# A change to a kernel

A Trainium2 kernel in raw Bass. Each change is traced through the code before it is run; then its result is given, and at the end why.

## The inputs

From the reference program:

~~~python
kernel_name = 'mk_adaln_ffn_d4_seqx_r8_6ba9fa'
~~~

The reference program's inputs, by name, type and shape:

~~~text
x: float32 [64, 32, 128]
cond_8: float32 [64, 8]
L0_cond_weight: float32 [8, 128, 128]
L0_cond_mask: float32 [128, 128]
L0_cond_bias: float32 [128]
L0_ffn_Wg: float32 [8, 128]
L0_ffn_ln_scale: float32 [8, 128]
L0_ffn_ln_bias: float32 [8, 128]
L0_ffn_W1: float32 [8, 128, 32]
L0_ffn_b1: float32 [8, 32]
L0_ffn_W2: float32 [8, 32, 128]
L0_ffn_b2: float32 [8, 128]
L1_cond_skill_gate: float32 [8, 128, 512]
L1_cond_skill_up: float32 [8, 128, 512]
L1_cond_skill_down: float32 [8, 512, 128]
L1_cond_shared_gate: float32 [128, 512]
L1_cond_shared_up: float32 [128, 512]
L1_cond_shared_down: float32 [512, 128]
L1_ffn_gate_w: float32 [128, 32]
L1_ffn_shared_gate_w: float32 [128, 256]
L1_ffn_shared_up_w: float32 [128, 256]
L1_ffn_shared_down_w: float32 [256, 128]
L1_ffn_routed_gate_w: float32 [32, 128, 256]
L1_ffn_routed_up_w: float32 [32, 128, 256]
L1_ffn_routed_down_w: float32 [32, 256, 128]
L2_cond_W_base: float32 [128, 128]
L2_cond_b_base: float32 [128]
L2_cond_As: float32 [8, 16, 128]
L2_cond_Bs: float32 [8, 128, 16]
L2_ffn_weight: float32 [128, 128]
L2_ffn_ln_gamma: float32 [128]
L2_ffn_ln_beta: float32 [128]
L3_cond_W_up: float32 [8, 256, 128]
L3_cond_b_up: float32 [8, 256]
L3_cond_W_gate: float32 [8, 256, 128]
L3_cond_b_gate: float32 [8, 256]
L3_cond_W_down: float32 [8, 128, 256]
L3_cond_b_down: float32 [8, 128]
L3_ffn_k0: bool [256, 512]
L3_ffn_k1: bool [512, 512]
L3_ffn_k2: bool [512, 128]
L3_ffn_s0: float32 []
L3_ffn_s1: float32 []
L3_ffn_s2: float32 []
~~~

## The kernel

This version passes the check below. Parts that the changes do not touch are left out, as marked.

~~~python
from contextlib import ExitStack
import numpy as np
import concourse.bass as bass
from concourse import mybir
F32 = mybir.dt.float32
F32R = mybir.dt.float32r
BF16 = mybir.dt.bfloat16
# ... lines 8 to 13 stand in the diff
NSEQ, SEQ = 64, 32
NTOK = NSEQ * SEQ
NT = NTOK // P
SPT = P // SEQ
CH = 512
NC = NTOK // CH
TPC = CH // P
E = 8
H0 = 32
I1 = 512
EF, IF = 32, 256
I3 = 256
# ... lines 26 to 29 left out
G1 = worst_groups(2 * NSEQ, E, SPT)
G3 = worst_groups(NSEQ, E, SPT)
GF = NT + EF - 1
# ... lines 33 to 35 left out
W3C = 3 * I3 + 5
RING1, RINGF, RING3, RINGX = 6, 12, 8, 4
MAGIC = 1.5 * 2.0 ** 23
B1, BF = I1 // P, IF // P
UNIT_G1 = NC * B1
UNIT_FS = UNIT_G1 + G1
UNIT_FR = UNIT_FS + NC * BF
UNIT_G3 = UNIT_FR + GF
SINK_G1 = NC
SINK_FS = SINK_G1 + G1
SINK_FR = SINK_FS + NC
SINK_G3 = SINK_FR + GF
def f32_constants():
    p = np.arange(P)[:, None]
    q = np.arange(P)[None, :]
    return {
# ... lines 52 to 54 left out
        "place": np.tile(np.arange(SPT * G1)[None, :], (P, 1)),
        "spill": np.tile(NTOK + SEQ * (np.arange(SPT * G1)[None, :] % (2 * SPT)), (P, 1)),
        "group": np.tile(np.arange(max(G1, GF, G3))[None, :], (P, 1)),
        "steps_seq": np.tile(SPT * np.arange(NSEQ // SPT)[None, :], (P, 1)),
        "rev": np.tile(EF - np.arange(EF)[None, :], (P, 1)),
        "before": (p < q)[:, 0:EF],
        "lane": p,
        "first": p < NSEQ,
        "second": p >= NSEQ,
        "absent": -1000.0 * (p >= NSEQ),
        "inner": np.tile((np.arange(EF * NT)[None, :] % NT != 0), (P, 1)),
# ... lines 66 to 78 left out
    at, where = 0, {}
# ... lines 80 to 99 left out
def at_least(e, sem, value):
    if value > 0:
        e.wait_ge(sem, value)
# ... lines 103 to 114 left out
def chunk(c):
    return slice(c * CH, (c + 1) * CH)
# ... lines 117 to 127 left out
    core = Core()
    core.nc, core.ctx, core.A, core.out = nc, ctx, A, out
    core.where32, core.where16 = where32, where16
    core.S = Signals(nc, ctx)
    memory(core)
    return core
def memory(core):
# ... lines 135 to 140 left out
    def put(name, shape, dt=F32, at=top):
        tensor = nc.alloc_sbuf_tensor_at(name, shape, dt, offset=at[0])
        at[0] += -(-int(np.prod(shape[1:])) * size_of[dt] // 32) * 32
        return tensor
    core.cst = put("cst", [P, sum(n for _, n in core.where32.values())])
    core.csb = put("csb", [P, sum(n for _, n in core.where16.values())], BF16)
    core.xT = put("xT", [P, NTOK])
    core.mixT = put("mixT", [P, NTOK + 2 * P])
    core.small = put("small", [P, 2048])
    core.scratch = put("scratch", [P, 1088])
    core.ints = put("ints", [P, 1024], I32)
    core.hotb1 = put("hotb1", [P, E], BF16)
    core.hotb3 = put("hotb3", [P, E], BF16)
    core.at1 = put("at1", [P, SPT * G1], BF16)
    core.at3 = put("at3", [P, SPT * G3], BF16)
    core.xg = put("xg", [P, RINGX, P])
    core.gated = put("gated", [P, 2, I1])
    core.hid = put("hid", [P, 3, I1])
    core.compared = put("compared", [P, NT * EF])
    core.hotF = put("hotF", [P, NT * EF], BF16)
    core.upto = put("upto", [P, NT * EF], BF16)
    core.shared1 = put("shared1", [P, W1C])
    core.sharedF = put("sharedF", [P, W1F])
    core.adaT = put("adaT", [P, P])
    core.wbT = put("wbT", [P, P])
    core.adbT = put("adbT", [P, P])
    core.bb2 = put("bb2", [P, P])
    core.lng2 = put("lng2", [P, 2])
    core.wraw = put("wraw", [P, P])
    core.wq = put("wq", [P, P])
    core.s3 = put("s3", [P, 3])
    core.w3 = put("w3", [P, RING3, W3C])
    ring, feed = top[0], top[0] + RING1 * W1C * 4
    core.w1 = put("w1", [P, RING1, W1C])
    core.wf = put("wf", [P, RINGF, W1F], at=[ring])
    core.bhi = put("bhi", [P, 2, 4 * CH], F32R, at=[ring])
    core.blo = put("blo", [P, 2, 4 * CH], F32R, at=[ring + 8 * CH * 4])
    assert max(16 * CH * 4, RINGF * W1F * 4) <= RING1 * W1C * 4
    at = [feed]
    core.l0w = put("l0w", [P, (E + 1) * P], at=at)
    core.maskT = core.l0w[:, E * P:]
    core.cond_all = put("cond_all", [P, E * NSEQ], at=at)
    core.scaled = put("scaled", [P, 2, E, CH], at=at)
    core.l0p = put("l0p", [P, L0P], at=at)
    core.w10, core.w20 = core.l0p[:, 0:E * H0], split(core.l0p[:, E * H0:E * H0 + 2 * P], 2)
    core.lnsT, core.wg0, core.b10, core.l0b = (core.l0p[:, L0P - b:L0P - a] for a, b in (
        (E + 3, 3 * E + 3), (3, E + 3), (1, 3), (0, 1)))
    core.b10s = put("b10s", [P, 2], at=at)
    core.w10s = put("w10s", [P, E * H0], at=at)
    core.w10b = put("w10b", [P, E * H0], at=at)
    core.b20 = put("b20", [E, 3 * P], at=at)
    core.b20p = put("b20p", [E, 3 * P], BF16, at=at)
    core.oh0 = put("oh0", [P, NT * E], BF16, at=at)
    core.ohT = put("ohT", [E, NTOK], BF16, at=at)
    core.gated0 = put("gated0", [P, 2, CH], at=at)
    core.h0 = put("h0", [P, 2, 2, CH], at=at)
    core.yT = put("yT", [P, NTOK], at=at)
    core.xhat = put("xhat", [P, NT, P], at=at)
    assert at[0] <= end, (at[0], end)
    at = [feed]
    core.mix_rows = put("mix_rows", [P, NT, P], at=at)
    core.sorted_rows = put("sorted_rows", [P, NT, P], at=at)
    core.sortedT = put("sortedT", [P, NTOK], at=at)
    core.routed = put("routed", [P, NTOK], at=at)
    core.rows2 = put("rows2", [P, NT, P], at=at)
    core.xn = put("xn", [P, NTOK], at=at)
    core.hsT = put("hsT", [P, NC, CH], at=at)
    core.kraw = put("kraw", [P, 2 * F3 + 4 * F3 + 4 * P], U8, at=at)
    core.kf = put("kf", [P, 2 * F3], at=at)
    core.w3a = put("w3a", [P, F3], F32R, at=at)
    core.w3b = put("w3b", [P, 4 * F3], F32R, at=at)
    core.w3d = put("w3d", [P, 4 * P], F32R, at=at)
    assert at[0] <= end, (at[0], end)
# ... lines 214 to 221 stand in the diff
    def dram(name, n):
        return nc.dram_tensor(name, [n, P], F32).ap()
    core.sorted_dram = dram("sorted_dram", NTOK)
    core.routed_dram = dram("routed_dram", NTOK)
    small_tiles(core)
def c32(core, name, rows=P):
    at, n = core.where32[name]
    return core.cst[0:rows, at:at + n]
def c16(core, name, rows=P):
    at, n = core.where16[name]
    return core.csb[0:rows, at:at + n]
def some(core, n):
    core.small_at += n
# ... lines 235 to 243 stand in the diff
    core.wpair, core.hpair, core.hfirst = some(core, 1), some(core, E), some(core, E)
    core.wones, core.atf = core.scratch[:, 0:P], core.scratch[:, P:P + SPT * G1]
    core.route1, core.route3 = Core(), Core()
    for r, groups in ((core.route1, G1), (core.route3, G3)):
        r.groups = groups
        r.hot, r.hotb, r.at = ((core.hpair, core.hotb1, core.at1) if r is core.route1 else
                               (core.hfirst, core.hotb3, core.at3))
        r.upto, r.place = some(core, E), some(core, 1)
        r.src, r.dst, r.first = some_ints(core, SPT * groups), some_ints(core, SPT * groups), some_ints(core, groups)
    core.scale1 = some(core, SPT * G1)
    core.var = [some(core, TPC) for _ in range(2 * NC)]
    core.rstd = [some(core, TPC) for _ in range(2 * NC)]
    core.stats0, core.best0, core.stats2 = some(core, 6 * NT), some(core, NT), some(core, 6 * NT)
    core.bestF, core.score = some(core, NT), some(core, NT)
    core.placeF, core.firstF, core.tileF = some_ints(core, NT), some_ints(core, GF), some_ints(core, GF)
    core.countF, core.beginF, core.pairsF, core.earlierF = (some(core, 1)[0:EF, :] for _ in range(4))
    core.ofpair, core.onehotF = some(core, 4 * P)[0:EF, :], some(core, GF)[0:EF, :]
    core.maskF = some(core, GF)
# ... lines 262 to 267 stand in the diff
    return 2 + E // 2 * (c + 1)
LAYER1_ROUND = 2 + E // 2 * NC
def sync_program(core, e):
    A, S = core.A, core.S
    e.dma_start(core.xT[:, chunk(0)], A["xT"][:, chunk(0)]).then_inc(S["got_xT0"], 16)
# ... lines 273 to 275 left out
    e.dma_start(core.xT[:, chunk(2)], A["xT"][:, chunk(2)]).then_inc(S["got_xT2"], 16)
    e.dma_start(core.cst[:, :], A["cst"]).then_inc(S["got_cst"], 16)
    e.dma_start(core.shared1[:, :], A["w1c"][0]).then_inc(S["got_shared1"], 16)
    for to, of in ((core.adaT[:, :], A["adaT"]), (core.wbT[:, :], A["wbT"]), (core.adbT[:, :], A["adbT"]),
                   (core.bb2[:, :], A["bb2"].partition_broadcast(P)), (core.lng2[:, :], A["lng2"]), (core.wraw[:, :], A["wraw"])):
        e.dma_start(to, of).then_inc(S["got_w2"], 16)
    for i in range(3):
        e.dma_start(core.s3[:, i:i + 1], A[f"s{i}"].partition_broadcast(P)).then_inc(S["got_s3"], 16)
    e.dma_start(core.sharedF[:, :], A["w1f"][0]).then_inc(S["got_sharedF"], 16)
    e.wait_ge(S["route_first"], 1)
# ... lines 286 to 292 stand in the diff
            for name, at, n in (("k0", 0, 2 * F3), ("k1", 2 * F3, 4 * F3), ("k2", 6 * F3, 4 * P)):
                e.dma_start(core.kraw[:, at:at + n], A[name]).then_inc(S["got_k"], 16)
    e.wait_ge(S["route_first"], 2)
    for i in range(RING3):
# ... lines 297 to 308 stand in the diff
    for t in range(NT):
# ... lines 310 to 326 stand in the diff
    e.memset(core.halves, -0.5).then_inc(S["halves"], 1)
    e.wait_ge(S["got_l0p"], 16)
    e.tensor_tensor(split(core.w10s[:, :], E), split(core.w10, E), bc(core.lnsT[:, 0:E], H0), ALU.mult).then_inc(S["w10s"], 1)
    e.tensor_tensor(split(core.w10b[:, :], E), split(core.w10, E), bc(core.lnsT[:, E:2 * E], H0), ALU.mult).then_inc(S["w10b"], 1)
# ... lines 331 to 335 left out
    for g in range(G1):
        if g >= RINGX:
            e.wait_ge(S["gu"], UNIT_G1 + g - RINGX + 1)
        gpsimd_columns(core, e, core.route1, g)
    e.memset(core.routed[:, :], 0.0).then_inc(S["routed_zero"], 1)
    for j in range(NT):
# ... lines 342 to 345 left out
        e.indirect_dma_start(core.sorted_dram, bass.IndirectOffsetOnAxis(core.placeF[:, j:j + 1], 0),
                             core.mix_rows[:, j, :], None).then_inc(S[f"sorted_{j % 4}"], 16)
    e.wait_ge(S["kept_routed"], 16 * NT)
    for c in range(NC):
        for t in range(TPC):
            j = c * TPC + t
            e.indirect_dma_start(core.rows2[:, j, :], None, core.routed_dram,
                                 bass.IndirectOffsetOnAxis(core.placeF[:, j:j + 1], 0)).then_inc(S[f"back_{c}"], 16)
# ... lines 354 to 359 left out
    for i in range(G3):
        e.wait_ge(S["gu"], UNIT_G3 + i - RINGX + 1)
        gpsimd_columns(core, e, core.route3, i)
def gpsimd_power(core, e, n):
# ... lines 364 to 371 stand in the diff
    interleave([(2, tensor_maps(core, e)), (1, tensor_routing(core, e)),
                *((rounds_of(c), tensor_layer0(core, e, c)) for c in range(NC)),
                (LAYER1_ROUND, tensor_mixture1(core, e))])
    tensor_ffn1(core, e)
# ... lines 376 to 382 left out
def tensor_maps(core, e):
    S, bank = core.S, core.bank
    for c in range(NC):
        k = 4 * (c % 2)
        for g in range(E):
            if g == 0:
                at_least(e, S["gelu0"], 2 * (c - 2) + 1)
# ... lines 390 to 394 left out
            elif g % 2:
                yield
        yield
def tensor_routing(core, e):
    S, b = core.S, core.bank[7]
    for _ in range(13):
        yield
    for nth, r in ((1, core.route1), (2, core.route3)):
        W = SPT * r.groups
# ... lines 404 to 417 left out
        made = e.matmul(b[0:1, 160:160 + W], c16(core, "ones")[:, 0:1], r.at[:, :], start=True, stop=True)
# ... lines 419 to 430 left out
def tensor_layer0(core, e, c):
    S, bank = core.S, core.bank
# ... lines 433 to 448 left out
        made = e.matmul(bank[b2][:, t * E:(t + 1) * E], core.yT[:, tile[t]], core.wg0, start=True, stop=True)
    made.then_inc(S["logits0"], 1)
    at_least(e, S["x1"], c - 1)
# ... lines 452 to 460 left out
        made = e.transpose(half[:, block(t)], core.oh0[:, j * E:(j + 1) * E], c16(core, "ident"))
# ... lines 462 to 465 left out
    elif c == 2:
# ... lines 467 to 469 left out
    for h, k, k2 in ((0, b0, b2), (1, b3, b1)):
# ... lines 471 to 475 left out
        elif c == 3:
            yield
            e.wait_ge(S["gelu0"], 2 * c + 1)
        e.matmul(bank[k][:, :], core.w10s[:, block(h)], core.yT[:, chunk(c)], start=True, stop=True).then_inc(S["up0"], 1)
        e.wait_ge(S["ohT"], c + 1)
        e.matmul(bank[k2][:, :], core.csb[0:E, spread + h * P:spread + (h + 1) * P], core.ohT[:, chunk(c)],
# ... lines 482 to 485 left out
    to = bank[b1][:, :]
    for h in range(2):
        e.matmul(to, core.w20[:, h, :], core.h0[:, i, h, :], start=h == 0, stop=False)
    for n in range(3):
        made = e.matmul(to, core.b20p[:, block(n)], core.ohT[:, chunk(c)], start=False, stop=n == 2)
    made.then_inc(S["out0"], 1)
def tensor_first(core, e, n, w, width, xT, wide):
    S, bank = core.S, core.bank
    if wide:
        g, u, at = n % 2, 2 + n % 2, 0
    else:
        g = u = n % 4
        at = width
# ... lines 499 to 501 left out
        made = e.matmul(bank[u][:, at + b * P:at + (b + 1) * P], w[:, width + b * P:width + (b + 1) * P], xT, start=True, stop=True)
    made.then_inc(S["gu"], 1)
def tensor_first_shared(core, e, n, w, b, width, xT):
    S, bank = core.S, core.bank
    e.matmul(bank[n % 2][:, :], w[:, block(b)], xT, start=True, stop=True)
    e.matmul(bank[2 + n % 2][:, :], w[:, width + b * P:width + (b + 1) * P], xT, start=True, stop=True).then_inc(S["gu"], 1)
def tensor_mixture1(core, e):
    S, bank = core.S, core.bank
    def first_products(n):
# ... lines 511 to 513 left out
        elif n == 1:
            e.wait_ge(S["x1"], 3)
        at_least(e, S["hid"], n - 1)
        if n < UNIT_G1:
            c, b = divmod(n, B1)
            e.wait_ge(S["x1"], c + 1)
            tensor_first_shared(core, e, n, core.shared1, b, I1, core.xT[:, chunk(c)])
        else:
            g = n - UNIT_G1
# ... lines 523 to 525 left out
    def second_products(n):
        e.wait_ge(S["hid"], n + 1)
        if n < UNIT_G1:
            c, b = divmod(n, B1)
            if b == 0:
                if c == 0:
                    e.wait_ge(S["yT"], 4)
                elif c == 1:
                    e.wait_ge(S["x1"], 4)
                at_least(e, S["sink"], c - 1)
            e.matmul(bank[4 + c % 2][:, :], core.shared1[:, 2 * I1 + b * P:2 * I1 + (b + 1) * P], core.hid[:, n % 3, :],
                     start=b == 0, stop=b == B1 - 1).then_inc(S["down"], 1)
        else:
            g = n - UNIT_G1
            s = SINK_G1 + g
            e.wait_ge(S["sink"], s - 1)
            for b in range(B1):
# ... lines 543 to 553 stand in the diff
    def first_products(n):
        e.wait_ge(S["hid"], n - 1)
        c, b = divmod(n - UNIT_FS, BF)
        if n == UNIT_FS:
            e.wait_ge(S["got_sharedF"], 16)
        tensor_first_shared(core, e, n, core.sharedF, b, IF, core.mixT[:, chunk(c)])
    def second_products(n):
        c, b = divmod(n - UNIT_FS, BF)
        if b == 0:
            e.wait_ge(S["sink"], SINK_FS + c - 1)
            if c == 1:
                e.wait_ge(S["totals_read"], 1)
        e.wait_ge(S["hid"], n + 1)
        e.matmul(bank[4 + c % 2][:, :], core.sharedF[:, 2 * IF + b * P:2 * IF + (b + 1) * P], core.hid[:, n % 3, :],
                 start=b == 0, stop=b == BF - 1).then_inc(S["down"], 1)
    def turn_mixture(c):
        if c == 0:
            e.wait_ge(S["prepared2_read"], 1)
        at_least(e, S["mix_rows"], c)
        transposes(core, e, 7, lambda t: core.mixT[:, block(c * TPC + t)]).then_inc(S["mix_turned"], 1)
    e.wait_ge(S["sink"], SINK_FS)
    for j in range(NT):
        h, at = divmod(j, NT // 2)
        made = e.matmul(bank[6 - h][:, at * EF:(at + 1) * EF], core.mixT[:, block(j)], core.gate_w, start=True, stop=True)
        if at == NT // 2 - 1:
            made.then_inc(S["logitsF"], 1)
    first_products(UNIT_FS)
    turn_mixture(0)
    first_products(UNIT_FS + 1)
    second_products(UNIT_FS)
    e.wait_ge(S["uptoF"], 1)
    last = split(core.upto[:, :], EF)[:, :, NT - 1]
    e.matmul(bank[6][:, :], c16(core, "not_before"), core.hotF[:, :], start=True, stop=False)
    e.matmul(bank[6][:, :], c16(core, "ones"), core.upto[:, :], start=False, stop=True)
    e.matmul(bank[5][:, 0:EF], c16(core, "ones"), last, start=True, stop=True)
    e.matmul(bank[5][0:EF, 64:65], last, c16(core, "ones")[:, 0:1], start=True, stop=True).then_inc(S["countedF"], 1)
    first_products(UNIT_FS + 2)
    e.wait_ge(S["countF"], 1)
    e.matmul(bank[5][0:EF, 65:66], c32(core, "before", EF), core.countF, start=True, stop=True).then_inc(S["begunF"], 1)
    second_products(UNIT_FS + 1)
    turn_mixture(1)
    first_products(UNIT_FS + 3)
    e.wait_ge(S["pairsF"], 1)
    e.matmul(bank[5][0:EF, 66:67], c32(core, "before", EF), core.pairsF, start=True, stop=True).then_inc(S["earlierF"], 1)
    second_products(UNIT_FS + 2)
    turn_mixture(2)
    first_products(UNIT_FS + 4)
    second_products(UNIT_FS + 3)
# ... lines 602 to 605 left out
        made = e.matmul(bank[6][:, 64 * k:64 * k + GF], core.ofpair[:, block(k)], core.onehotF, start=True, stop=True)
    made.then_inc(S["pairs"], 1)
    for n in range(UNIT_FS + 5, UNIT_FR):
        first_products(n)
        second_products(n - 1)
    second_products(UNIT_FR - 1)
    def turn(t):
        if t == 0:
            e.wait_ge(S["pairs_read"], 1)
        elif t == 1:
            e.wait_ge(S["mix_rows"], NC)
        e.wait_ge(S[f"got_sorted_{t // TPC}"], 16)
        at_least(e, S["sortedT"], t - 1)
        e.transpose(bank[6 + t % 2][:, 0:P], core.sorted_rows[:, t, :], c32(core, "ident")).then_inc(S["sorted_turned"], 1)
    def first_pair(p):
        n = UNIT_FR + p
# ... lines 622 to 628 stand in the diff
        e.wait_ge(S["sink"], s - 1)
        e.wait_ge(S["hid"], n + 1)
        for b in range(BF):
            made = e.matmul(bank[4 + s % 2][:, 0:P], core.hid[:, n % 3, block(b)], core.wf[:, p % RINGF, 2 * IF + b * P:2 * IF + (b + 1) * P],
                            start=b == 0, stop=b == BF - 1)
        made.then_inc(S["down"], 1)
# ... lines 635 to 643 left out
def tensor_layer2(core, e):
    S, bank = core.S, core.bank
# ... lines 646 to 650 left out
    for c in range(NC):
# ... lines 652 to 654 left out
        e.matmul(bank[c][:, :], core.wq[:, :], core.xn[:, chunk(c)], start=True, stop=True).then_inc(S["quantised"], 1)
def tensor_chunk2(core, e, c):
    S, bank = core.S, core.bank
# ... lines 658 to 666 left out
    e.matmul(bank[b1][:, :], core.adaT[:, :], core.xT[:, chunk(c)], start=True, stop=True).then_inc(S["lowered"], 1)
# ... lines 668 to 670 left out
    for t in range(TPC):
        to = bank[b0][:, block(t)]
        e.matmul(to, core.xT[:, tile[t]], core.wbT[:, :], start=True, stop=False)
        made = e.matmul(to, core.hsT[:, c, block(t)], core.adbT[:, :], start=False, stop=True)
# ... lines 675 to 680 left out
def tensor_mixture3(core, e):
    S, bank = core.S, core.bank
    def first_products(i):
        n = UNIT_G3 + i
        if i == 0:
            e.wait_ge(S["x3"], NC)
        e.wait_ge(S["hid"], n - 3)
        e.wait_ge(S[f"got_w3_{i % RING3}"], 16 * (i // RING3 + 1))
# ... lines 689 to 699 stand in the diff
        if i < G3:
            first_products(i)
        if 0 <= i - 2 < G3:
            second_products(i - 2)
def ffn3_order():
    for f in range(4):
        yield "first", 0, f
    for c in range(NC):
        for f in range(4):
            yield "second", c, f
            for g in ((0, 1), (2,), (3,), ())[f]:
                if c + 1 < NC:
                    yield "first", c + 1, g
# ... lines 713 to 718 left out
PLACE3 = {step: n + 1 for n, step in enumerate(s for s in ffn3_order() if s[0] in ("first", "second"))}
def tensor_ffn3(core, e):
    S, bank = core.S, core.bank
    for what, c, f in ffn3_order():
        if what == "third":
            at_least(e, S["turned4"], c - 1)
            e.wait_ge(S["evicted3"], PLACE3["second", c, 3])
            for x in range(8):
                f, half = divmod(x, 2)
                made = e.matmul(bank[6 + c % 2][:, :], core.w3d[:, block(f)], (core.bhi, core.blo)[half][:, c % 2, chunk(f)],
# ... lines 729 to 731 left out
        if what == "turn":
            e.wait_ge(S["x4"], c + 1)
            transposes(core, e, 6 + c % 2, lambda t: core.xT[:, block(c * TPC + t)]).then_inc(S["x4_turned"], 1)
            continue
        n = PLACE3[what, c, f]
        k = n % 6
        at_least(e, S["evicted3"], n - 6)
# ... lines 739 to 745 stand in the diff
            e.wait_ge(S["evicted3"], PLACE3["first", c, 3])
            for x in range(8):
                b, half = divmod(x, 2)
                made = e.matmul(bank[k][:, :], core.w3b[:, b * F3 + f * P:b * F3 + (f + 1) * P],
                                (core.ahi, core.alo)[half][:, c % 2, chunk(b)], start=x == 0, stop=x == 7)
        made.then_inc(S["made3"], 1)
def scalar_program(core, e):
    A, S = core.A, core.S
    e.dma_start(core.l0w[:, :], A["l0w"]).then_inc(S["got_l0w"], 16)
    e.dma_start(core.l0p[:, :], A["l0p"]).then_inc(S["got_l0p"], 16)
    e.dma_start(core.xT[:, chunk(1)], A["xT"][:, chunk(1)]).then_inc(S["got_xT1"], 16)
    e.dma_start(core.xT[:, chunk(3)], A["xT"][:, chunk(3)]).then_inc(S["got_xT3"], 16)
# ... lines 758 to 768 left out
def scalar_maps(core, e):
    S = core.S
    for c in range(NC):
# ... lines 772 to 776 left out
        e.activation(core.yT[:, chunk(c)], core.bank[4 * (c % 2)][:, :], ACT.Identity, bias=core.l0b[:, 0:1],
# ... lines 778 to 780 left out
    S = core.S
# ... lines 782 to 785 left out
    e.activation(core.ex, core.cond2, ACT.Exp, bias=core.minus1, scale=1.0).then_inc(S["ex"], 1)
def scalar_layer0(core, e, c):
    S, bank = core.S, core.bank
# ... lines 789 to 793 left out
    e.activation(core.ohT[:, chunk(c)], bank[b2][0:E, 0:CH // 2].bitcast(BF16), ACT.Copy).then_inc(S["ohT"], 1)
    e.wait_ge(S["xhat_turned"], c + 1)
    e.activation(core.yT[:, chunk(c)], bank[b3][:, :], ACT.Copy).then_inc(S["xh_turned"], 1)
    yield
    for h, k in ((0, b0 if c < 3 else b3), (1, b3)):
# ... lines 799 to 802 left out
        at_least(e, S["h0"], 2 * c + h - 1)
# ... lines 804 to 806 left out
def scalar_gate(core, e, n, width, func, k):
    S = core.S
    at_least(e, S["hid"], n - 1)
    e.wait_ge(S["gu"], n + 1)
    e.activation(core.gated[:, n % 2, 0:width], core.bank[k][:, 0:width], func).then_inc(S["gated"], 1)
def scalar_mixture1(core, e):
    for n in range(UNIT_FS):
        scalar_gate(core, e, n, CH, ACT.Gelu_apprx_tanh, n % 2)
        yield
def scalar_ffn1(core, e):
    S, bank = core.S, core.bank
    def rows_of_mixture(c):
# ... lines 819 to 821 left out
        for t in range(TPC):
            j = c * TPC + t
            made = e.activation(core.mix_rows[:, j, :], bank[7][:, block(t)], ACT.Copy, scale=core.score[:, j:j + 1])
        made.then_inc(S["mix_rows"], 1)
    scalar_gate(core, e, UNIT_FS, CH, ACT.Silu, UNIT_FS % 2)
    e.wait_ge(S["hotF"], 2)
    e.activation(core.score, core.bestF, ACT.Sigmoid).then_inc(S["score"], 1)
    for m in range(1, NC * BF):
        if m <= NC:
            rows_of_mixture(m - 1)
        scalar_gate(core, e, UNIT_FS + m, CH, ACT.Silu, (UNIT_FS + m) % 2)
    def tile(t):
        e.wait_ge(S["sorted_turned"], t + 1)
        e.activation(core.sortedT[:, block(t)], bank[6 + t % 2][:, 0:P], ACT.Copy).then_inc(S["sortedT"], 1)
# ... lines 836 to 843 left out
def scalar_chunk2(core, e, c):
    S, bank = core.S, core.bank
# ... lines 846 to 850 left out
    e.activation(core.xn[:, chunk(c)], bank[2 * c + 1][:, :], ACT.Identity, bias=core.lng2[:, 1:2],
                 scale=core.lng2[:, 0:1]).then_inc(S["xnT"], 1)
    yield
def scalar_mixture3(core, e):
    S, bank = core.S, core.bank
    def gate(i):
        n = UNIT_G3 + i
        e.wait_ge(S["hid"], n - 1)
        e.wait_ge(S["gu"], n + 1)
        for b in range(I3 // P):
# ... lines 861 to 885 stand in the diff
            e.wait_ge(S["x4_turned"], c + 1)
            e.activation(core.x_out[:, c * TPC:(c + 1) * TPC, :], split(bank[6 + c % 2][:, :], TPC), ACT.Copy).then_inc(S["turned4"], 1)
            continue
        n = PLACE3[what, c, f]
        e.wait_ge(S["made3"], n)
        if what == "first":
            if c >= 2:
                e.wait_ge(S["made3"], PLACE3["second", c - 2, 3])
            e.activation(core.ahi[:, c % 2, chunk(f)], bank[n % 6][:, :], ACT.Relu).then_inc(S["high3"], 1)
        else:
            if c >= 2:
                e.wait_ge(S["third3"], c - 1)
            e.activation(core.bhi[:, c % 2, chunk(f)], bank[n % 6][:, :], ACT.Relu).then_inc(S["high3"], 1)
# ... lines 899 to 907 left out
def first_max(core, e, step, logits, m, n, best, tmp, hot, done=None):
# ... lines 909 to 921 left out
    made = e.tensor_tensor(hot, tmp, bc(top, n), ALU.is_equal)
# ... lines 923 to 927 left out
def mean_var(core, e, step, stats, n, index, eps):
# ... lines 929 to 932 left out
    b = step(e.tensor_tensor(apart, v[:, 1, :], v[:, 4, :], ALU.subtract))
# ... lines 934 to 943 left out
def bf16_parts(e, step, x, parts, rest, done):
# ... lines 945 to 947 left out
    s = step(e.tensor_tensor(rest[:, 0:n], x, parts[:, 0:n], ALU.subtract))
# ... lines 949 to 951 left out
    s = step(e.tensor_tensor(rest[:, n:2 * n], rest[:, 0:n], parts[:, n:2 * n], ALU.subtract))
    e.wait_ge(step.sem, s)
    e.tensor_copy(parts[:, 2 * n:3 * n], rest[:, n:2 * n]).then_inc(done, 1)
def vector_scalings(core, e):
    S, nseq = core.S, CH // SEQ
    for c in range(NC):
        for g in range(E):
# ... lines 959 to 965 left out
            if g == 0:
                e.wait_ge(S[f"got_xT{c}"], 16)
                at_least(e, S["mapped"], c - 1)
            e.tensor_tensor(split(core.scaled[:, c % 2, g, :], nseq), split(core.xT[:, chunk(c)], nseq),
                            bc(core.cond_all[:, g * NSEQ + c * nseq:g * NSEQ + (c + 1) * nseq], SEQ), ALU.mult).then_inc(S["scaled"], 1)
            if g % 2:
                yield
def vector_choose(core, e, step):
    S, cond = core.S, core.cond2
# ... lines 975 to 1013 left out
    first, second = c32(core, "first"), c32(core, "second")
# ... lines 1015 to 1022 left out
def vector_route(core, e, step, nth, r):
    S, groups, b = core.S, r.groups, core.bank[7]
    W = SPT * groups
# ... lines 1026 to 1030 left out
    pair, high, to = (core.scratch[0:1, 624 + k * SPT * G1:624 + k * SPT * G1 + W] for k in range(3))
# ... lines 1032 to 1041 left out
    s = step(e.tensor_tensor(start, r.upto, ngroups, ALU.subtract))
    e.wait_ge(step.sem, s)
    s = step(e.scalar_tensor_tensor(pos, start, float(SPT), b[:, 0:E], ALU.mult, ALU.add))
# ... lines 1045 to 1065 left out
    e.tensor_scalar(r.first[0:1, :], expert, float(P if nth == 1 else 0), None, ALU.add).then_inc(S["route_first"], 1)
# ... lines 1067 to 1073 left out
    s = step(e.tensor_scalar(high, pair, float(NSEQ), -float(NSEQ), ALU.is_ge, ALU.mult))
    e.wait_ge(step.sem, s)
    s = step(e.tensor_tensor(high, high, pair, ALU.add))
    e.wait_ge(step.sem, s)
    e.tensor_scalar(r.src[0:1, :], high, float(SEQ), None, ALU.mult).then_inc(S["route_src"], 1)
    s = step(e.scalar_tensor_tensor(to, high, float(SEQ), spill, ALU.mult, ALU.subtract))
    yield
    e.wait_ge(step.sem, s)
    e.tensor_tensor(to, to, b[0:1, 160:160 + W], ALU.mult).then_inc(S["route_read"], 1)
    e.wait_ge(S["route_read"], nth)
    e.tensor_tensor(r.dst[0:1, :], to, spill, ALU.add).then_inc(S["route_dst"], 1)
    yield
def vector_routing(core, e, step):
    yield from vector_choose(core, e, step)
    yield from vector_route(core, e, step, 1, core.route1)
    for _ in range(6):
        yield
    yield from vector_route(core, e, step, 2, core.route3)
    yield from vector_prepare2(core, e, step)
def vector_prepare2(core, e, step):
    S, b = core.S, core.bank[7]
# ... lines 1095 to 1110 left out
    s = step(e.tensor_scalar(core.wq[:, :], core.wq[:, :], MAGIC, -1.0, ALU.subtract, ALU.max))
    e.wait_ge(step.sem, s)
    e.tensor_scalar(core.wq[:, :], core.wq[:, :], 1.0, None, ALU.min).then_inc(S["wq"], 1)
def vector_layer0(core, e, step, c):
    S, bank = core.S, core.bank
# ... lines 1116 to 1134 left out
        made = e.tensor_scalar(core.xhat[:, tiles[t], :], bank[b1][:, block(t)], minus[:, t:t + 1], core.rstd[c][:, t:t + 1],
                               ALU.add, ALU.mult)
# ... lines 1137 to 1140 left out
    for h, k2 in ((0, b2), (1, b1)):
        if c == 3 and h == 1:
            yield
        at_least(e, S["out0"], c - 1)
# ... lines 1145 to 1149 left out
    e.tensor_tensor(core.xT[:, chunk(c)], core.xT[:, chunk(c)], bank[b1][:, :], ALU.add).then_inc(S["x1"], 1)
def vector_hidden(core, e, n, width, up):
    S = core.S
    at_least(e, S["down"], n - 2)
    e.wait_ge(S["gated"], n + 1)
    e.tensor_tensor(core.hid[:, n % 3, 0:width], core.gated[:, n % 2, 0:width], up, ALU.mult).then_inc(S["hid"], 1)
def vector_mixture1(core, e, step):
    S, bank, r = core.S, core.bank, core.route1
    def sink_chunk(c):
        e.wait_ge(S["down"], B1 * (c + 1))
        e.tensor_copy(core.mixT[:, chunk(c)], bank[4 + c % 2][:, :]).then_inc(S["sink"], 1)
    def sink_group(g):
# ... lines 1162 to 1182 stand in the diff
    S, bank = core.S, core.bank
    HT, hot = NT // 2, split(core.hotF[:, :], EF)
    def hidden(m):
        n = UNIT_FS + m
        vector_hidden(core, e, n, CH, bank[2 + n % 2][:, :])
    def sink_chunk(c):
        e.wait_ge(S["down"], UNIT_FS + BF * (c + 1))
        e.tensor_tensor(core.xT[:, chunk(c)], core.xT[:, chunk(c)], bank[4 + c % 2][:, :], ALU.add).then_inc(S["sink"], 1)
    for h in range(2):
        tiles, cols = slice(h * HT, (h + 1) * HT), slice(h * HT * EF, (h + 1) * HT * EF)
        e.wait_ge(S["logitsF"], h + 1)
        run(first_max(core, e, step, split(bank[6 - h][:, 0:HT * EF], HT), HT, EF, core.bestF[:, tiles],
# ... lines 1195 to 1199 left out
    total, begin, place = some(core, EF), some(core, EF), some(core, NT)
    s = step(e.tensor_copy(total, bank[5][:, 0:EF]))
    e.tensor_copy(core.countF, bank[5][0:EF, 64:65]).then_inc(S["countF"], 1)
    e.wait_ge(step.sem, s)
    s = step(e.tensor_tensor_scan(begin, c32(core, "ones")[:, 0:EF], total, 0.0, ALU.mult, ALU.add))
    e.wait_ge(step.sem, s)
    s = step(e.tensor_tensor(begin, begin, total, ALU.subtract))
    def places(h):
        tiles = slice(h * HT, (h + 1) * HT)
        tmp = split(core.compared[:, :], EF)[:, :, tiles]
        e.wait_ge(step.sem, step.n)
        s = step(e.tensor_tensor(tmp, split(bank[6][:, :], EF)[:, :, tiles], bc(begin, HT), ALU.add))
# ... lines 1212 to 1220 left out
    first, last, any_ = (some(core, 1)[0:EF, :] for _ in range(3))
    floor = -0.498
    e.wait_ge(S["begunF"], 1)
    s = step(e.tensor_copy(core.beginF, bank[5][0:EF, 65:66]))
    e.wait_ge(step.sem, s)
    a = step(e.tensor_scalar(first, core.beginF, 1.0 / P, floor, ALU.mult, ALU.add))
# ... lines 1227 to 1230 left out
    a = step(e.tensor_scalar(first, first, MAGIC, None, ALU.add))
# ... lines 1232 to 1234 left out
    a = step(e.tensor_scalar(first, first, MAGIC, None, ALU.subtract))
    e.wait_ge(step.sem, b)
    b = step(e.tensor_scalar(last, last, MAGIC, 1.0, ALU.subtract, ALU.add))
    c = step(e.tensor_scalar(any_, core.countF, 0.5, None, ALU.is_ge))
    e.wait_ge(step.sem, b)
    b = step(e.tensor_tensor(last, last, first, ALU.subtract))
# ... lines 1241 to 1244 left out
    s = step(e.tensor_copy(core.earlierF, bank[5][0:EF, 66:67]))
    e.wait_ge(step.sem, s)
    e.wait_ge(S["pairsF"], 1)
    apart, upto, end = (some(core, 1)[0:EF, :] for _ in range(3))
    past, group = some(core, GF)[0:EF, :], c32(core, "group", EF)[:, 0:GF]
    a = step(e.tensor_tensor(upto, core.earlierF, core.pairsF, ALU.add))
    b = step(e.tensor_tensor(apart, first, core.earlierF, ALU.subtract))
# ... lines 1252 to 1255 left out
    for k, v in enumerate((c32(core, "lane", EF), apart, core.beginF, end)):
        step(e.tensor_scalar(core.ofpair[:, block(k)], c32(core, "ones", EF), v, None, ALU.mult))
    e.wait_ge(step.sem, a)
    e.scalar_tensor_tensor(core.onehotF, group, core.earlierF, past, ALU.is_ge, ALU.subtract).then_inc(S["ofpair"], 1)
    e.tensor_copy(some(core, 1)[0:EF, :], core.earlierF).then_inc(S["totals_read"], 1)
# ... lines 1261 to 1266 left out
    tile, tok, low = (some(core, GF) for _ in range(3))
    e.tensor_scalar(core.firstF, of[0], float(P), float(P), ALU.mult, ALU.add).then_inc(S["firstF"], 1)
# ... lines 1269 to 1272 left out
    step(e.tensor_copy(core.tileF, tile))
    s = step(e.tensor_scalar(tok, tile, c32(core, "lane"), None, ALU.add))
    e.wait_ge(step.sem, s)
    s = step(e.tensor_tensor(low, tok, of[2], ALU.is_ge))
# ... lines 1277 to 1279 left out
    e.tensor_tensor(core.maskF, low, tok, ALU.mult).then_inc(S["pairs_read"], 1)
# ... lines 1281 to 1283 left out
    hidden(7)
    sink_chunk(3)
    def sink_pair(p):
        n, s = UNIT_FR + p, SINK_FR + p
# ... lines 1288 to 1294 stand in the diff
        e.scalar_tensor_tensor(to, bank[4 + s % 2][:, 0:P], core.maskF[:, p:p + 1], to, ALU.mult, ALU.add).then_inc(S["sink"], 1)
    for p in range(GF + 2):
        if p < GF:
            n = UNIT_FR + p
# ... lines 1299 to 1301 left out
def vector_layer2(core, e, step):
    S, bank = core.S, core.bank
# ... lines 1304 to 1311 left out
    most = float(np.float32(128.0 - 1e-5)) / 128.0
    step(e.tensor_scalar(core.most, bank[6][:, 0:1], most, None, ALU.mult))
    s = step(e.tensor_scalar(core.least, bank[6][:, 0:1], -most, None, ALU.mult))
    e.wait_ge(step.sem, s)
    def clipped(c):
        part = core.xn[:, chunk(c)]
        e.tensor_scalar(part, part, core.most, core.least, ALU.min, ALU.max).then_inc(S["clipped"], 1)
    def added(c):
        e.wait_ge(S["quantised"], c + 1)
        e.scalar_tensor_tensor(core.xT[:, chunk(c)], bank[c][:, :], core.beta, core.xT[:, chunk(c)], ALU.mult, ALU.add).then_inc(S["x3"], 1)
# ... lines 1322 to 1326 left out
def vector_chunk2(core, e, step, c, peak):
    S, bank = core.S, core.bank
    b0, b1, nseq = 2 * c, 2 * c + 1, CH // SEQ
# ... lines 1330 to 1332 left out
    e.tensor_tensor(core.xT[:, chunk(c)], core.xT[:, chunk(c)], bank[b0][:, :], ALU.add).then_inc(S["x2"], 1)
# ... lines 1334 to 1338 left out
    e.tensor_tensor(split(core.hsT[:, c, :], nseq), split(bank[b1][:, :], nseq), bc(core.wx[:, c * nseq:(c + 1) * nseq], SEQ),
# ... lines 1340 to 1354 left out
        made = e.tensor_scalar(tile, tile, minus[:, t:t + 1], core.rstd[NC + c][:, t:t + 1], ALU.add, ALU.mult)
# ... lines 1356 to 1360 left out
    step(e.tensor_reduce(peak[:, c:c + 1], core.xn[:, chunk(c)], AX_X, ALU.max, apply_absolute_value=True))
def vector_signs(core, e, step):
    S, kf, s3 = core.S, core.kf, core.s3
# ... lines 1364 to 1383 left out
    step(e.tensor_tensor(core.w3a[:, :], kf[:, 0:F3], kf[:, F3:2 * F3], ALU.subtract))
# ... lines 1385 to 1390 left out
def vector_mixture3(core, e, step):
    S, bank = core.S, core.bank
    def hidden(i):
        n = UNIT_G3 + i
        e.wait_ge(S["down"], n - 2)
        e.wait_ge(S["gated"], n + 1)
        for b in range(I3 // P):
            made = e.scalar_tensor_tensor(core.hid[:, n % 3, block(b)], bank[n % 4][:, I3 + b * P:I3 + (b + 1) * P],
# ... lines 1399 to 1421 stand in the diff
            e.wait_ge(S["third3"], c + 1)
            e.scalar_tensor_tensor(core.xT[:, chunk(c)], bank[6 + c % 2][:, :], core.last_scale, core.xT[:, chunk(c)],
                                   ALU.mult, ALU.add).then_inc(S["x4"], 1)
            continue
        n = PLACE3[what, c, f]
        e.wait_ge(S["high3"], n)
        high, low = (core.ahi, core.alo) if what == "first" else (core.bhi, core.blo)
        e.scalar_tensor_tensor(low[:, c % 2, chunk(f)], bank[n % 6][:, :], 0.0, high[:, c % 2, chunk(f)].bitcast(F32),
                               ALU.max, ALU.subtract).then_inc(S["evicted3"], 1)
def build(nc, A, out, where32, where16):
    with ExitStack() as ctx:
        core = start(nc, ctx, A, out, where32, where16)
# ... lines 1434 to 1439 left out
def laid_out(x):
# ... lines 1441 to 1448 left out
    tokens = get("x").reshape(NTOK, P)
    cond = get("cond_8")
    arrays = {
# ... lines 1452 to 1462 left out
        "w1c": np.concatenate([np.concatenate([get("L1_cond_shared_" + n)[None], get("L1_cond_skill_" + n)])
                               if n != "down" else
                               side(np.concatenate([get("L1_cond_shared_down")[None], get("L1_cond_skill_down")]))
                               for n in ("gate", "up", "down")], 2),
        "w1f": np.concatenate([np.concatenate([get(f"L1_ffn_shared_{n}_w")[None], get(f"L1_ffn_routed_{n}_w")])
                               if n != "down" else
                               side(np.concatenate([get("L1_ffn_shared_down_w")[None], get("L1_ffn_routed_down_w")]))
                               for n in ("gate", "up", "down")], 2),
        "w3c": np.concatenate([turned(get("L3_cond_W_up")), turned(get("L3_cond_W_gate")),
                               side(turned(get("L3_cond_W_down"))),
                               *(turned(get("L3_cond_b_" + n).reshape(E, -1, P)) for n in ("up", "gate", "down"))], 2),
# ... lines 1474 to 1478 left out
def kernel(**inputs):
# ... lines 1480 to 1485 left out
    out = nc.dram_tensor("out_x", (NTOK, P), F32, kind="ExternalOutput").ap()
    build(nc, A, out, where32, where16)
    result = run_bass_kernel_spmd(nc, [{f"in_{n}": a for n, a in arrays.items()}], core_ids=[0]).results[0]["out_x"]
    return result.reshape(NSEQ, SEQ, P)
~~~

## The check

Each version is built for the chip and then run in the instruction-level simulator with its race detector on. The run must end, and the outputs must be finite and agree with the reference within bounds. A version can fail by a data race, a semaphore race, a deadlock, NaN or inf, wrong values, a read of memory that it has not written, or a refusal by the build. The simulator fills memory that was never written with NaN and refuses most reads of bytes that still belong to an earlier tile.

## Change 1, to the kernel above

~~~diff
--- before.py
+++ after.py
@@ -8,6 +8,7 @@
 I32 = mybir.dt.int32
 U8 = mybir.dt.uint8
 ALU = mybir.AluOpType
+ENGINE = mybir.EngineType
 ACT = mybir.ActivationFunctionType
 AX_X = mybir.AxisListType.X
 P = 128
@@ -214,8 +215,9 @@
     at = [feed]
     core.ahi = put("ahi", [P, 2, 4 * CH], F32R, at=at)
     core.alo = put("alo", [P, 2, 4 * CH], F32R, at=at)
-    core.uhi = put("uhi", [P, NTOK + 2 * P], F32R, at=at)
-    core.ulo = put("ulo", [P, NTOK + 2 * P], F32R, at=at)
+    core.uhi = put("uhi", [P, NTOK], F32R, at=at)
+    core.ulo = put("ulo", [P, NTOK], F32R, at=at)
+    core.uT = core.mixT
     core.x_out = split(core.mixT[:, 0:NTOK], NT)
     core.bank = [core.ctx.enter_context(nc.psum_tensor(f"bank{i}", [P, CH], F32)) for i in range(8)]
     core.small_at = core.ints_at = 0
@@ -235,9 +237,10 @@
     assert core.small_at <= core.small.shape[1], core.small_at
     return core.small[:, core.small_at - n:core.small_at]
 def some_ints(core, n):
-    core.ints_at += n
+    at = core.ints_at
+    core.ints_at += -(-n // 4) * 4
     assert core.ints_at <= core.ints.shape[1], core.ints_at
-    return core.ints[:, core.ints_at - n:core.ints_at]
+    return core.ints[:, at:at + n]
 def small_tiles(core):
     core.cond2, core.condT, core.gate_w, core.halves = some(core, E), some(core, NSEQ), some(core, EF), some(core, NT)
     core.minus1, core.ex = some(core, 1), some(core, E)
@@ -262,6 +265,10 @@
     core.absw, core.wx, core.top2, core.top_row = some(core, 1), some(core, NSEQ), some(core, 1), some(core, 1)
     core.beta, core.most, core.least = some(core, 1), some(core, 1), some(core, 1)
     core.last_scale = some(core, 1)
+def entries(core, engine, table, first, n, most):
+    return core.nc.values_load_multi_w_load_instructions(
+        table[0:1, first:first + n], engines=(engine,), min_val=0, max_val=most,
+        skip_runtime_bounds_check_because="the routing makes these entries with minima and maxima")[1]
 def uses(slot, n, ring):
     return (n - slot + ring - 1) // ring
 def rounds_of(c):
@@ -286,7 +293,7 @@
     for g in range(G1):
         if g >= RING1:
             e.wait_ge(S["down"], UNIT_G1 + g - RING1 + 1)
-        row = e.value_load(core.route1.first[0:1, g:g + 1], min_val=0, max_val=E * P)
+        row, = entries(core, ENGINE.SP, core.route1.first, g, 1, E * P)
         e.dma_start(core.w1[:, g % RING1, :], rows_of(A["w1c"])[bass.ds(row, P), :]).then_inc(S[f"got_w1_{g % RING1}"], 16)
         if g == RING1:
             e.wait_ge(S["x1"], NC)
@@ -297,12 +304,14 @@
         sync_third(core, e, i)
     e.wait_ge(S["firstF"], 1)
     e.wait_ge(S["down"], UNIT_FS)
-    for p in range(RINGF):
+    for p in range(4):
         sync_pair(core, e, p)
     for j in range(4):
         e.wait_ge(S[f"sorted_{j}"], 16 * NT // 4)
     for c in range(NC):
         e.dma_start(core.sorted_rows[:, c * TPC:(c + 1) * TPC, :], tiles_of(core.sorted_dram[c * CH:(c + 1) * CH])).then_inc(S[f"got_sorted_{c}"], 16)
+    for p in range(4, RINGF):
+        sync_pair(core, e, p)
     for p in range(RINGF, GF):
         e.wait_ge(S["down"], UNIT_FR + p - RINGF + 1)
         sync_pair(core, e, p)
@@ -310,17 +319,17 @@
         e.wait_ge(S["sink"], SINK_FR + t + EF)
         e.dma_start(core.routed_dram[t * P:(t + 1) * P], core.routed[:, block(t)]).then_inc(S["kept_routed"], 16)
     for i in range(RING3, G3):
-        e.wait_ge(S["sink"], SINK_G3 + i - RING3 + 1)
+        e.wait_ge(S[f"sink3_{i % 2}"], (i - RING3) // 2 + 1)
         sync_third(core, e, i)
     for c in range(NC):
         e.wait_ge(S["turned4"], c + 1)
         e.dma_start(tiles_of(core.out)[:, c * TPC:(c + 1) * TPC, :], core.x_out[:, c * TPC:(c + 1) * TPC, :]).then_inc(S["stored"], 16)
     e.wait_ge(S["stored"], 16 * NC)
 def sync_pair(core, e, p):
-    row = e.value_load(core.firstF[0:1, p:p + 1], min_val=P, max_val=EF * P)
+    row, = entries(core, ENGINE.SP, core.firstF, p, 1, EF * P)
     e.dma_start(core.wf[:, p % RINGF, :], rows_of(core.A["w1f"])[bass.ds(row, P), :]).then_inc(core.S[f"got_wf_{p % RINGF}"], 16)
 def sync_third(core, e, i):
-    row = e.value_load(core.route3.first[0:1, i:i + 1], min_val=0, max_val=(E - 1) * P)
+    row, = entries(core, ENGINE.SP, core.route3.first, i, 1, (E - 1) * P)
     e.dma_start(core.w3[:, i % RING3, :], rows_of(core.A["w3c"])[bass.ds(row, P), :]).then_inc(core.S[f"got_w3_{i % RING3}"], 16)
 def gpsimd_program(core, e):
     S = core.S
@@ -364,8 +373,7 @@
     e.wait_ge(core.S["var"], n + 1)
     e.tensor_tensor(core.rstd[n], core.var[n], core.halves[:, 0:TPC], ALU.pow).then_inc(core.S["rstd"], 1)
 def gpsimd_columns(core, e, r, g):
-    for s in range(SPT):
-        at = e.value_load(r.src[0:1, SPT * g + s:SPT * g + s + 1], min_val=0, max_val=NTOK - SEQ)
+    for s, at in enumerate(entries(core, ENGINE.Pool, r.src, SPT * g, SPT, NTOK - SEQ)):
         made = e.tensor_copy(core.xg[:, g % RINGX, s * SEQ:(s + 1) * SEQ], core.xT[:, bass.ds(at, SEQ)])
     made.then_inc(core.S["xg"], 1)
 def tensor_program(core, e):
@@ -543,11 +551,13 @@
                 made = e.matmul(bank[4 + s % 2][:, 0:P], core.w1[:, g % RING1, 2 * I1 + b * P:2 * I1 + (b + 1) * P],
                                 core.hid[:, n % 3, block(b)], start=b == 0, stop=b == B1 - 1)
             made.then_inc(S["down"], 1)
-    for n in range(UNIT_FS + 1):
+    for n in range(UNIT_FS + 2):
         if n < UNIT_FS:
             first_products(n)
-        if n >= 1:
+        if 1 <= n <= UNIT_G1:
             second_products(n - 1)
+        elif n >= UNIT_G1 + 2:
+            second_products(n - 2)
         yield
 def tensor_ffn1(core, e):
     S, bank = core.S, core.bank
@@ -622,7 +632,7 @@
         e.wait_ge(S[f"got_wf_{p % RINGF}"], 16 * (p // RINGF + 1))
         e.wait_ge(S["hid"], n - 1 if p < 2 else n - 3)
         e.wait_ge(S["sortedT"], min(p + 1, NT))
-        at = e.value_load(core.tileF[0:1, p:p + 1], min_val=0, max_val=NTOK - P)
+        at, = entries(core, ENGINE.PE, core.tileF, p, 1, NTOK - P)
         tensor_first(core, e, n, core.wf[:, p % RINGF, :], IF, core.sortedT[:, bass.ds(at, P)], False)
     def second_pair(p):
         n, s = UNIT_FR + p, SINK_FR + p
@@ -689,11 +699,11 @@
         e.wait_ge(S["xg"], G1 + i + 1)
         tensor_first(core, e, n, core.w3[:, i % RING3, :], I3, core.xg[:, i % RINGX, :], False)
     def second_products(i):
-        n, s = UNIT_G3 + i, SINK_G3 + i
-        e.wait_ge(S["sink"], s - 1)
+        n = UNIT_G3 + i
+        at_least(e, S[f"sink3_{i % 2}"], i // 2 - 1)
         e.wait_ge(S["hid"], n + 1)
         for b in range(I3 // P):
-            made = e.matmul(bank[4 + s % 2][:, 0:P], core.w3[:, i % RING3, 2 * I3 + b * P:2 * I3 + (b + 1) * P],
+            made = e.matmul(bank[4 + i % 4][:, 0:P], core.w3[:, i % RING3, 2 * I3 + b * P:2 * I3 + (b + 1) * P],
                             core.hid[:, n % 3, block(b)], start=b == 0, stop=b == I3 // P - 1)
         made.then_inc(S["down"], 1)
     for i in range(G3 + 2):
@@ -739,7 +749,7 @@
         if what == "first":
             if c == 0 and f == 0:
                 e.wait_ge(S["signs"], 1)
-                e.wait_ge(S["sink"], SINK_G3 + G3)
+            e.wait_ge(S["u_low"], c + 1)
             for x in range(2):
                 made = e.matmul(bank[k][:, :], core.w3a[:, block(f)], (core.uhi, core.ulo)[x][:, chunk(c)], start=x == 0, stop=x == 1)
         else:
@@ -861,25 +871,32 @@
             made = e.activation(core.gated[:, n % 2, block(b)], bank[n % 4][:, block(b)], ACT.Silu,
                                 bias=core.w3[:, i % RING3, 3 * I3 + b:3 * I3 + b + 1], scale=1.0)
         made.then_inc(S["gated"], 1)
-    def high(i):
-        n, s = UNIT_G3 + i, SINK_G3 + i
+    def sink(i):
+        n = UNIT_G3 + i
         if i == 0:
             e.wait_ge(S["route_dst"], 2)
+        at = entries(core, ENGINE.Activation, core.route3.dst, SPT * i, SPT, NTOK + 2 * P - SEQ)
         e.wait_ge(S["down"], n + 1)
-        e.wait_ge(S["sink"], s - 1)
         for q in range(SPT):
-            at = e.value_load(core.route3.dst[0:1, SPT * i + q:SPT * i + q + 1], min_val=0, max_val=NTOK + 2 * P - SEQ)
-            made = e.activation(core.uhi[:, bass.ds(at, SEQ)], bank[4 + s % 2][:, q * SEQ:(q + 1) * SEQ], ACT.Identity,
+            made = e.activation(core.uT[:, bass.ds(at[q], SEQ)], bank[4 + i % 4][:, q * SEQ:(q + 1) * SEQ], ACT.Identity,
                                 bias=core.w3[:, i % RING3, W3C - 1:W3C], scale=1.0)
-        made.then_inc(S["high"], 1)
+        made.then_inc(S["sink3_0"], 1)
     for i in range(G3 + 2):
         if i < G3:
             gate(i)
-        if 0 <= i - 2 < G3:
-            high(i - 2)
+        if 0 <= i - 2 < G3 and i % 2 == 0:
+            sink(i - 2)
 def scalar_ffn3(core, e):
     S, bank = core.S, core.bank
+    def high_half(c):
+        if c == 0:
+            e.wait_ge(S["sink3_0"], (G3 + 1) // 2)
+            e.wait_ge(S["sink3_1"], G3 // 2)
+        e.activation(core.uhi[:, chunk(c)], core.uT[:, chunk(c)], ACT.Copy).then_inc(S["u_high"], 1)
+    high_half(0)
     for what, c, f in ffn3_order():
+        if (what, f) == ("second", 0) and c + 1 < NC:
+            high_half(c + 1)
         if what == "third":
             continue
         if what == "turn":
@@ -1162,21 +1179,21 @@
         s = SINK_G1 + g
         if g == 0:
             e.wait_ge(S["route_dst"], 1)
+        at = entries(core, ENGINE.DVE, r.dst, SPT * g, SPT, NTOK + 2 * P - SEQ)
         e.wait_ge(S["down"], UNIT_G1 + g + 1)
         e.wait_ge(S["sink"], s)
         for q in range(SPT):
             slot = SPT * g + q
-            at = e.value_load(r.dst[0:1, slot:slot + 1], min_val=0, max_val=NTOK + 2 * P - SEQ)
-            to = core.mixT[:, bass.ds(at, SEQ)]
+            to = core.mixT[:, bass.ds(at[q], SEQ)]
             made = e.scalar_tensor_tensor(to, bank[4 + s % 2][:, q * SEQ:(q + 1) * SEQ], core.scale1[:, slot:slot + 1], to, ALU.mult, ALU.add)
         made.then_inc(S["sink"], 1)
     e.memset(core.mixT[:, NTOK:], 0.0)
-    for n in range(UNIT_FS + 1):
+    for n in range(UNIT_FS + 2):
         if n < UNIT_FS:
             vector_hidden(core, e, n, CH, bank[2 + n % 2][:, :])
-        if n - 1 >= UNIT_G1:
-            sink_group(n - 1 - UNIT_G1)
-        elif n and n % B1 == 0:
+        if n >= UNIT_G1 + 2:
+            sink_group(n - 2 - UNIT_G1)
+        elif n and n <= UNIT_G1 and n % B1 == 0:
             sink_chunk(n // B1 - 1)
         yield
 def vector_ffn1(core, e, step):
@@ -1288,7 +1305,7 @@
         if p == 0:
             e.wait_ge(S["routed_zero"], 1)
             e.wait_ge(S["pairs_read"], 1)
-        at = e.value_load(core.tileF[0:1, p:p + 1], min_val=0, max_val=NTOK - P)
+        at, = entries(core, ENGINE.DVE, core.tileF, p, 1, NTOK - P)
         to = core.routed[:, bass.ds(at, P)]
         e.wait_ge(S["down"], n + 1)
         e.wait_ge(S["sink"], s)
@@ -1399,23 +1416,29 @@
                                           core.w3[:, i % RING3, 3 * I3 + 2 + b:3 * I3 + 3 + b], core.gated[:, n % 2, block(b)],
                                           ALU.add, ALU.mult)
         made.then_inc(S["hid"], 1)
-    def low(i):
-        s = SINK_G3 + i
-        e.wait_ge(S["high"], i + 1)
+    def sink(i):
+        n = UNIT_G3 + i
+        at = entries(core, ENGINE.DVE, core.route3.dst, SPT * i, SPT, NTOK + 2 * P - SEQ)
+        e.wait_ge(S["down"], n + 1)
         for q in range(SPT):
-            at = e.value_load(core.route3.dst[0:1, SPT * i + q:SPT * i + q + 1], min_val=0, max_val=NTOK + 2 * P - SEQ)
-            made = e.scalar_tensor_tensor(core.ulo[:, bass.ds(at, SEQ)], bank[4 + s % 2][:, q * SEQ:(q + 1) * SEQ],
-                                          core.w3[:, i % RING3, W3C - 1:W3C], core.uhi[:, bass.ds(at, SEQ)].bitcast(F32),
-                                          ALU.add, ALU.subtract)
-        made.then_inc(S["sink"], 1)
+            made = e.tensor_scalar(core.uT[:, bass.ds(at[q], SEQ)], bank[4 + i % 4][:, q * SEQ:(q + 1) * SEQ],
+                                   core.w3[:, i % RING3, W3C - 1:W3C], None, ALU.add)
+        made.then_inc(S["sink3_1"], 1)
     for i in range(G3 + 2):
         if i < G3:
             hidden(i)
-        if 0 <= i - 2 < G3:
-            low(i - 2)
+        if 0 <= i - 2 < G3 and i % 2:
+            sink(i - 2)
 def vector_ffn3(core, e):
     S, bank = core.S, core.bank
+    def low_half(c):
+        e.wait_ge(S["u_high"], c + 1)
+        e.tensor_tensor(core.ulo[:, chunk(c)], core.uT[:, chunk(c)], core.uhi[:, chunk(c)].bitcast(F32),
+                        ALU.subtract).then_inc(S["u_low"], 1)
+    low_half(0)
     for what, c, f in ffn3_order():
+        if (what, f) == ("second", 0) and c + 1 < NC:
+            low_half(c + 1)
         if what == "turn":
             continue
         if what == "third":
~~~

### Trace

1. Hunks in order.
 - `ENGINE = mybir.EngineType` is added.
 - `uhi`, `ulo` shrink from NTOK+2P to NTOK columns; `core.uT = core.mixT`.
 - `some_ints` rounds each start up to four entries.
 - `entries` wraps a multi-value register load; it replaces `value_load` on SP, Pool, PE, Activation and DVE.
 - Sync: `sync_pair` 0..3, then the sorted rows, then pairs 4..11; the layer 3 refill waits on `sink3_0`/`sink3_1`.
 - Tensor mixture 1: group second products lag by two rounds.
 - Tensor mixture 3: output banks 4 + i%4, waits on `sink3_*`; FFN 3 "first" waits on `u_low`.
 - Scalar: even groups sink to `uT`, then `high_half`.
 - Vector: mixture 1 sinks lag by two; odd layer 3 groups sink to `uT`, then `low_half`.

2. Space and overlays. `ahi` and `alo` take 16384 bytes each from `feed`, so `uhi` is at 32..40 KiB and `ulo` at 40..48 KiB. In the other layout these are `rows2` and `xn`. Are those still in use? `first_products(0)` waits `x3 >= NC`, which follows the clipping, the matmuls on `xn` and every chunk 2 step. `high_half(0)` and `low_half(0)` come after all sinks, hence after that wait. No live overlap, and the footprint shrinks.

3. Integer table. With groups near (128+24)/4 = 38 and (64+24)/4 = 22 and GF = 16+31 = 47, the total is about 152+152+40+88+88+24+16+48+48 = 656 of 1024. `at:at + n` keeps exact widths, so the writers' shapes still agree. Group entry g starts at 4g, inside its table.

4. Register bounds. SP w1: max E*P = 1024, plus 128 rows = 1152 = (E+1)*P rows. Layer 3: 7*128+128 = 1024 rows. `dst`: NTOK+256-32, plus 32 columns, ends exactly at the width of `mixT`. The helper's internals are not printed; `row, =` fits a one-element list and `enumerate` a four-element one.

5. Sync order. Can pairs 4..11, now behind the sorted waits, starve the producer of `sorted_j`? The GpSimd scatters need `mix_rows` and `placeF`; the printed waits there need no `got_wf`. Tensor pair 4 waits `got_wf_4`, issued after DMAs whose inputs precede the pair phase. No cycle. The ring region is still guarded by `down >= UNIT_FS` ahead of all pairs.

6. Mixture 1 rounds, UNIT_G1 = 16. Rounds 1..16 issue second 0..15; round 17 issues none; round 18 issues second 16; round UNIT_FS+1 issues second UNIT_FS-1. Every unit appears once. Vector: `sink_chunk(3)` in round 16, `sink_group(0)` in round 18, the last group in round UNIT_FS+1.

7. Does the lag deadlock? Vector round 18: `hidden` 18 waits `down >= 16`, met by second 15 of tensor round 16. Round 19 waits `down >= 17`, met by second 16 in tensor round 18, which waits `hid >= 17`, vector round 16. Tensor round 20: second 18 waits `sink >= SINK_G1+1` = 5, which `sink_group(0)` in vector round 18 gives after `down >= 17`. In general `hidden(n)` needs tensor round n-1 and second of round n needs `sink_group` of vector round n-2. Closed.

8. Does the lag break a ring? `hid[n % 3]` is rewritten only after `down >= n-2`, so unit n-3 is consumed. `w1` slots are refilled after their own second product; the ring of 6 exceeds the lag. Output bank 4+s%2 waits `sink >= s-1`, so sink s-2 has read it. The wide product banks depend on `hid >= n-1`, unchanged.

9. Layer 3 output banks. i=4 waits `sink3_0 >= 1`, meaning group 0 was read from bank 4; i=5 waits `sink3_1 >= 1`, group 1 from bank 5; i=10 waits `sink3_0 >= 4`, groups 0,2,4,6. Each semaphore has a single incrementing engine. First use of banks 6 and 7 follows `x3 >= NC`, after the reads of `bank[6][:, 0:1]` and of the chunk 2 banks. Product banks are 0..3, so nothing collides. With separate banks the two sinks may run at once.

10. Refill of `w3`: i=8 waits `sink3_0 >= 1`, i=9 `sink3_1 >= 1`, i=21 `sink3_1 >= 7`, which is group 13 = 21-8. The sink reads the bias last and follows `down`, so all readers are finished.

11. Vector reads `route3.dst` in `sink(1)` with no wait on `route_dst`. Is its own earlier write ordered with the register load? Vector round 3 runs `hidden(3)`, which waits on `gated` of unit UNIT_G3+3. Scalar issues that gate after `sink(0)`, whose `e.wait_ge(S["route_dst"], 2)` has passed. The increment comes from the write itself, so the chain closes at `e.wait_ge(S["gated"], n + 1)`.

12. Old data in `mixT`. Its readers are vector's in-place `sink_group`, the gate logits, shared FFN and turns of layer 1, all before the pairs and layer 2. Real layer 3 destinations are one per sequence, so scalar and vector write disjoint columns and cover all 64 sequences. Pads go to NTOK + 32*(slot % 8): even groups use the first 128 spill columns, odd groups the second. The engines never share a pad column.

13. Pads of groups i and i+2 share columns on the same engine. Does anything order completion? `down` for group i depends only on `sink3` of group i-4. Between them only the engine's own order remains. The Trainium skill states that ScalarE and VectorE queues are strict FIFO, while warning that a same-engine read after write needs a semaphore. These are write after write with the same element pattern, and nobody reads the spill afterwards, so values cannot suffer. Whether a detector objects is the one open risk.

14. Halves. `high_half(0)` waits `sink3_0 >= (G3+1)//2` and `sink3_1 >= G3//2`; the loops reach i = G3+1, so both totals are made. `low_half(c)` waits `u_high >= c+1`, which also covers both sets of sinks. The operands are SBUF, `uhi` is read as F32, and `ulo` = `uT` - `uhi`: the same split as before with the bias already added. Finite and accurate.

15. FFN 3. Tensor "first" of c waits `u_low >= c+1`. For c=1, scalar and vector issue their halves on reaching ("second", 0, 0), before their waits for that step, while tensor has yet to issue first(1, 0). No cycle. Banks 4 and 5 are rewritten only after `u_low >= 1`, so all mixture 3 reads are over.

16. `x_out` shares `mixT`. Does the scalar write of chunk c hit a vector read in `low_half(c)`? The write waits `x4_turned`, which needs third c, second c and first c, and first waited `u_low >= c+1`. Later halves touch other chunks.

17. Remaining `sink` waits: the last routed store needs SINK_FR+15+32 = SINK_FR+47 = SINK_G3, still reached by the pairs. No printed line waits beyond it, or on `high`.

18. Weighing: counts, banks, rings and overlays all close. The riskiest new access is the shared `uT`, closed by the two waits in `high_half(0)` and by the pad parity. The same-engine pad overwrite and the unseen register helper leave residual doubt. The forecast is a pass.

Verdict before the run: it passes the check (chance of passing: 77 in 100).

### Result

The version failed with a data race.

~~~text
RaceCondition: Single-core race (core 0)
WRITE(mixT_52) without proper synchronization with prior op WRITE(mixT_52) which is Activation instruction #254, but this WRITE is only synchronized with Activation instructions through #253.
Prior Instruction I-1945 : ACT Activation out=[dt.float32@mixT_52_set:R[Activation_tmp_1943][[2304, 128], [1, 32]]] in=[dt.float32@bank6_set:[[512, 128], [1, 32]], dt.float32@w3_76_set+2318:[[6184, 128], [1, 1]], 1, 0] func=ActivationFunctionType.Identity 
Current Instruction I-1979 : ACT Activation out=[dt.float32@mixT_52_set:R[Activation_tmp_1977][[2304, 128], [1, 32]]] in=[dt.float32@bank4_set:[[512, 128], [1, 32]], dt.float32@w3_76_set+3864:[[6184, 128], [1, 1]], 1, 0] func=ActivationFunctionType.Identity 
~~~

## Trying a fix

Step 13 left exactly this risk open. `bank6` with offset 2318 = 3*773 - 1 fits group 2, the prior write; `bank4` with 3864 = 5*773 - 1 fits group 4. Each `sink` must wait for its own engine's earlier groups; `vector_mixture3` has the same slip.

~~~diff
--- before.py
+++ after.py
@@ -878,4 +878,5 @@
         at = entries(core, ENGINE.Activation, core.route3.dst, SPT * i, SPT, NTOK + 2 * P - SEQ)
         e.wait_ge(S["down"], n + 1)
+        at_least(e, S["sink3_0"], i // 2)
         for q in range(SPT):
             made = e.activation(core.uT[:, bass.ds(at[q], SEQ)], bank[4 + i % 4][:, q * SEQ:(q + 1) * SEQ], ACT.Identity,
@@ -1421,4 +1422,5 @@
         at = entries(core, ENGINE.DVE, core.route3.dst, SPT * i, SPT, NTOK + 2 * P - SEQ)
         e.wait_ge(S["down"], n + 1)
+        at_least(e, S["sink3_1"], i // 2)
         for q in range(SPT):
             made = e.tensor_scalar(core.uT[:, bass.ds(at[q], SEQ)], bank[4 + i % 4][:, q * SEQ:(q + 1) * SEQ],
~~~

Group i now writes only after i//2 sinks of its own parity have completed, so pad writes of groups 2 and 4, and of odd groups, are ordered. Every counted increment is issued earlier on the same engine, so no cycle can arise. Counts, banks and space stay unchanged. The remaining risk is a second fault in the halves or the register loads that this race hid; a pass is likely. Chance of passing: 90 in 100.

The patched version passed the check.

The run confirms that the two waits leave no reported race, deadlock or wrong value; the patched version was not run on a chip. The patch makes the order that the message found missing; no output value depended on it. No message tested the `sink3_1` line, so it is not proven alone. "fits group 2" and "groups 2 and 4" are too narrow: `bank6` with ring slot 2 also fits groups 10 and 18, and `bank4` with slot 4 fits 12 and 20.

## Why change 1 failed

The check takes two ScalarE or VectorE writes to the same bytes as ordered only when a wait or an explicit drain covers the earlier one's completion, even on one engine; the message shows that order missing for this pair of Activation writes. Before the change `e.wait_ge(S["sink"], s - 1)` in `high` gave it, through `low(i - 2)`. The same wait in the tensor engine's `second_products` gave it too, through `down`. The change removed the first and loosened the second, which now reaches back only to group i-4. The message names registers, not columns. That the shared bytes are spill columns follows from `spill` and from the sequences having separate places; some of the lines that fill `dst` are left out. The Trainium skill's PSUM page calls the ScalarE and VectorE queues strict FIFO, and `high_half` reads only `chunk(c)`, never the spill, so only the checker objects.

The trace in hindsight. Step 13 reached the exact place. It then argued "Between them only the engine's own order remains" and "values cannot suffer". That answers whether the chip is harmed, while the check also fails on two accesses that nothing orders.

Step 18 left it as "residual doubt" and forecast a pass. The printed code pointed the other way. The old `high` carried a `sink` wait beside its own `down` wait, and vector's `sink_group` keeps `e.wait_ge(S["sink"], s)`, a wait on its own engine's previous sink, even after this change. The trace never listed the removed wait in `high`, or the old `sink` wait in `second_products`, as the protection of the pads.

The recounts in steps 3, 9 and 10 hold. Step 12's parity holds between the engines, but says nothing within one.

To carry over. When a change moves register-addressed writes to new semaphores, find which groups share spill columns and check that a semaphore wait, directly or through other engines' waits, or an explicit drain covers the earlier write's completion, even on the same engine and even if nobody reads the bytes.
